# A change to a kernel

A Trainium2 kernel in raw Bass. Each change is traced through the code before it is run; then its result is given, and at the end why.

## The inputs

The reference program's inputs, by name, type and shape:

~~~text
x: float32 [3125, 256]
src: int32 [50000]
dst: int32 [50000]
edge_weight1: float32 [50000, 1]
L0_gnn_mW1: float32 [513, 256]
L0_gnn_mb1: float32 [256]
L0_gnn_ln_g: float32 [256]
L0_gnn_ln_b: float32 [256]
L0_gnn_mW2: float32 [256, 256]
L0_gnn_mb2: float32 [256]
L0_gnn_uW1: float32 [512, 256]
L0_gnn_ub1: float32 [256]
L0_gnn_uW2: float32 [256, 256]
L0_gnn_ub2: float32 [256]
L0_mix_Wqkv: float32 [1536, 256]
L0_mix_Wout: float32 [256, 512]
L0_mix_bout: float32 [256]
L0_ffn_gamma: float32 [256]
L0_ffn_beta: float32 [256]
L0_ffn_Wr: float32 [256, 8]
L0_ffn_br: float32 [8]
L0_ffn_W1: float32 [8, 256, 512]
L0_ffn_b1: float32 [8, 512]
L0_ffn_W2: float32 [8, 512, 256]
L0_ffn_b2: float32 [8, 256]
~~~

## The kernel

This version passes the check below. Parts that the changes do not touch are left out, as marked.

~~~python
import concourse.bass as bass
from concourse import mybir
from contextlib import ExitStack
F32 = mybir.dt.float32
F32R = mybir.dt.float32r
F16 = mybir.dt.float16
I32 = mybir.dt.int32
U32 = mybir.dt.uint32
U16 = mybir.dt.uint16
ALU = mybir.AluOpType
ACT = mybir.ActivationFunctionType
AX = mybir.AxisListType
EPS = 1e-5
ROUND = 12582912.0
RSQRT_MAGIC = 1597463007
class Steps:
    def __init__(self, engine, semaphore):
        self.engine, self.semaphore, self.count, self.turns = engine, semaphore, 0, None
    def did(self, instruction):
        instruction.then_inc(self.semaphore, 1)
        self.count += 1
    def join(self):
        self.engine.wait_ge(self.semaphore, self.count if self.turns is None else self.turns + self.count)
    def enter(self, index, first, per_turn):
        self.turns, self.start, self.per_turn = (index - first) * per_turn, self.count, per_turn
    def leave(self, trips):
        assert self.count - self.start == self.per_turn, (self.count, self.start)
        self.turns, self.count = None, self.start + self.per_turn * trips
def gps_layer(nc, x, src, dst, edge_weight1, mW1, mb1, ln_g, ln_b, mW2, mb2, uW1, ub1, uW2, ub2,
              Wqkv, Wout, bout, gamma, beta, Wr, br, W1, b1, W2, b2, out):
    N, D = x.shape
    E = src.shape[0]
    NP = 125
    NB = N // NP
    EC = E // NP
    KD = D // 128
    G = 2
    UE = 128 * G
    TURN = 6
    UNITS = -(-((E + NB * (UE - 1)) // UE) // TURN) * TURN
    TILES = UNITS * G
    HD = 64
    NQ = Wqkv.shape[0] // 3
    HEADS = NQ // HD
    QC = NQ // 128
    NE, _, HID = W1.shape
    HC = HID // 128
    TOPK = 2
    SLOT_TILES = (TOPK * N + NE * 127) // 128
    KT = TOPK * NB
    assert NP * NB == N and NP * EC == E and SLOT_TILES % 2 == 0 and D == 256
    dst_table = nc.dram_tensor("dst_table", [N, D], F32).ap()
    sorted_edges = nc.dram_tensor("sorted_edges", [128 * TILES, 4], F32).ap()
    expert_in = nc.dram_tensor("expert_in", [SLOT_TILES * 128, D], F32).ap()
    expert_out = nc.dram_tensor("expert_out", [SLOT_TILES * 128, D], F32).ap()
    ctx = ExitStack()
    with ctx:
        def sem(name):
            return ctx.enter_context(nc.semaphore(name))
        base = (nc.sbuf_base + 31) // 32 * 32
        place, size_of, filled, cursor = {}, {}, {}, [base]
        def region(name, size):
            place[name], size_of[name], filled[name] = cursor[0], size, 0
            cursor[0] += (size + 31) // 32 * 32
        def at(name, shape, dt, owner, byte=0):
            return nc.alloc_sbuf_tensor_at(name, shape, dt, offset=place[owner] + byte)
        def nbytes(shape, dt):
            n = {F16: 2, U16: 2}.get(dt, 4)
            for k in shape[1:]:
                n *= k
            return (n + 31) // 32 * 32
        def inside(name, shape, dt, owner):
            t = at(name, shape, dt, owner, filled[owner])
            filled[owner] += nbytes(shape, dt)
            assert filled[owner] <= size_of[owner], (owner, name, filled[owner])
            return t
        NODE = NB * D * 4
# ... lines 78 to 87 left out
        ctx.enter_context(nc.sbuf_tensor("arena", [128, (cursor[0] - base) // 4], F32))
        res = at("res_t", [128, NB, D], F32, "res")
        xn = at("xn_t", [128, NB, D], F32, "blocks")
        agg = at("agg_t", [128, NB, D], F32, "blocks")
# ... lines 92 to 94 left out
        recs = at("recs_t", [128, TILES, 4], F32, "edges")
# ... lines 96 to 109 left out
        defaults = at("defaults_t", [128, TILES // 12, 4], F32, "blocks", 20480)
# ... lines 111 to 120 left out
        dst_row = at("dst_row_t", [128, TURN, G, D], F32, "work")
        msg1 = at("msg1_t", [128, 3, G, D], F32, "work", 12288)
        hotT = at("hotT_t", [128, 2, UE], F32R, "work", 18432)
        msg1n = at("msg1n_t", [128, 2, G, D], F32, "work", 20480)
        msg1T = at("msg1T_t", [128, 2, KD, UE], F32, "work", 24576)
        msg2 = at("msg2_t", [128, 2, G, D], F32, "work", 28672)
# ... lines 127 to 142 left out
        w2c_raw = w("w2c_raw", [128, KD, D])
        w2c = w("w2c", [128, KD, D])
        hot = at("hot_t", [128, TURN, G, 128], F32, "weights", filled["weights"])
# ... lines 146 to 162 left out
        iota = s("iota", [128, 256])
        earlier = s("earlier", [128, 128])
        ones = s("ones", [128, 128])
# ... lines 166 to 186 left out
        unit_blk = s("unit_blk", [1, UNITS], I32)
# ... lines 188 to 191 left out
        stage_idx = s("stage_idx", [128, G * TURN], I32)
        stage_row = s("stage_row", [128, G * TURN])
        fence = s("fence", [1, TURN])
        est = s("est", [128, TURN, G, 6])
        emv = s("emv", [128, TURN, G, 2])
        nw_v = s("nw_v", [128, 2, G])
        nw_y = s("nw_y", [128, TURN, G])
        nw_t = s("nw_t", [128, 2, G])
        nw_i = s("nw_i", [128, 2, G], I32)
# ... lines 201 to 221 left out
        ps = ctx.enter_context(nc.psum_tensor("ps", [128, 8, 512], F32))
        def bank(b, n=512, rows=128, first=0):
            return ps[0:rows, b, first:first + n]
        edges_in, x_in, mw1_in, bw_in = sem("edges_in"), sem("x_in"), sem("mw1_in"), sem("bw_in")
        wmix_in, small_in, upd_w_in, uw1_in = sem("wmix_in"), sem("small_in"), sem("upd_w_in"), sem("uw1_in")
        defaults_out, zeros_out, recs_in, b2row_in = sem("defaults_out"), sem("zeros_out"), sem("recs_in"), sem("b2row_in")
# ... lines 228 to 231 left out
        rowcnt_ok, counts_ps, pos_ok, units_ok = sem("rowcnt_ok"), sem("counts_ps"), sem("pos_ok"), sem("units_ok")
        scattered = [sem(f"scattered{h}") for h in range(2)]
        var_ok, sd_ok, xn_ok, xnT_ps, xnT_sb = sem("var_ok"), sem("sd_ok"), sem("xn_ok"), sem("xnT_ps"), sem("xnT_sb")
        pads_ok, tab_ps, tab_sb, dst_sb = sem("pads_ok"), sem("tab_ps"), sem("tab_sb"), sem("dst_sb")
# ... lines 236 to 240 left out
        row_in = [sem(f"row_in{k}") for k in range(TURN)]
        hot_ready, hotT_ps, hotT_sb, pre_ps, pre_sb, msg1_sb, msg1n_sb = (sem(n) for n in (
            "hot_ready", "hotT_ps", "hotT_sb", "pre_ps", "pre_sb", "msg1_sb", "msg1n_sb"))
        msg1T_ps, msg1T_sb, msg2_ps, msg2_sb, sum_ps, sum_sb = (sem(n) for n in (
# ... lines 245 to 258 left out
        N_CONST, N_FILL = 5, 2
        N_DST = [(NB + 1) // 2, NB // 2]
        SMALL = 9
        CH = [list(range(t, min(t + 4, NB))) for t in range(0, NB, 4)]
        LAST = UNITS + 5
        def here(m, count):
            return not isinstance(m, int) or 0 <= m < count
        def steps(engine, body, first, last, trips_lo, trips_hi, turn):
            for n in range(first, turn * trips_lo):
                body(n, n % turn)
            with engine.Fori(trips_lo, trips_hi) as i:
                for k in range(turn):
                    body(turn * i + k, k)
            for n in range(turn * trips_hi, last):
                body(n, n % turn)
        def after(engine, semaphore, count):
            if not isinstance(count, int) or count > 0:
                engine.wait_ge(semaphore, count)
        block = ctx.enter_context(nc.Block())
        @block.sync
        def _(sp):
# ... lines 280 to 290 left out
            sp.dma_start(bw[1:2, :], mW1[2 * D:2 * D + 1, :]).then_inc(bw_in, 16)
            sp.dma_start(w2c_raw[:], mW2.rearrange("(k p) n -> p k n", p=128)).then_inc(small_in, 16)
            with nc.allow_non_contiguous_dma("vectors of 256 values, one value a partition"):
                for t, v in ((g_col, ln_g), (b_col, ln_b), (ub1_col, ub1), (gamma_col, gamma), (beta_col, beta)):
# ... lines 295 to 302 left out
            reps = 12
            sp.dma_start(sorted_edges.rearrange("(p a b) f -> p a (b f)", p=128, a=reps),
                         defaults[:].rearrange("p b f -> p (b f)").unsqueeze(1)
                         .broadcast_to([128, reps, TILES // 12 * 4])).then_inc(defaults_out, 16)
            reps = SLOT_TILES * D // 2048
            sp.dma_start(expert_in.rearrange("(p s) d -> p (s d)", p=128).rearrange("p (a b) -> p a b", a=reps),
                         zero_rows[:].unsqueeze(1).broadcast_to([128, reps, 2048])).then_inc(zeros_out, 16)
            sp.wait_ge(b2_hl, 1)
            sp.dma_start(b2pair[1:2, :], b2lo[:]).then_inc(b2row_in, 16)
# ... lines 312 to 331 left out
            def load_slots(m, k):
                if here(m, SLOT_TILES):
                    after(sp, sxT_ps, m - 3)
                    sp.dma_start(slot_x[k % 4][:], expert_in[bass.ts(m, 128), :]).then_inc(slot_in[k % 4], 16)
            def slots_step(n, k):
                load_slots(n + 3, k + 3)
                if here(n, SLOT_TILES):
                    sp.wait_ge(sy_sb, n + 1)
                    sp.dma_start(expert_out[bass.ts(n, 128), :], slot_y[k % 2][:]).then_inc(slot_out[k % 2], 16)
# ... lines 341 to 347 left out
        def _(pool):
# ... lines 349 to 370 left out
            def carry_wait(k):
                st.did(pool.tensor_tensor(fence[:, k:k + 1], eps_col[0:1, :], eps_col[0:1, :], ALU.add))
            def scatter_group(i):
                for h in range(2):
                    after(pool, scattered[h], i * 128)
                    st.did(pool.tensor_copy(scat_idx[0:NP, h, :], pos_i[0:NP, bass.ds(16 * i + 8 * h, 8)]))
                    st.did(pool.tensor_copy(scat_rec[0:NP, h], rec_sb[0:NP, bass.ds(16 * i + 8 * h, 8), :]))
                    st.join()
                    carry_wait(h)
                    for c in range(8):
                        pool.indirect_dma_start(
                            out=sorted_edges, out_offset=bass.IndirectOffsetOnAxis(scat_idx[0:NP, h, c:c + 1], 0),
                            in_=scat_rec[0:NP, h, c, :], in_offset=None).then_inc(scattered[h], 16)
            scatter_group(0)
            with pool.Fori(1, EC // 16) as i:
                st.enter(i, 1, 6)
                scatter_group(i)
            st.leave(EC // 16 - 1)
            pool.wait_ge(recs_in, 16)
            pool.wait_ge(mixG_sb, KD)
            for i in range(2):
                pool.wait_ge(dst_out[i], 16 * N_DST[i])
            st.did(pool.memset(hot[:], 0.0))
            st.join()
            def edge_group(i):
                for k in range(TURN):
                    after(pool, row_in[k], 32 * i)
                after(pool, hot_ready, 3 * TURN * i)
                st.did(pool.tensor_copy(stage_idx[:], recs[:, bass.ds(G * TURN * i, G * TURN), 0]))
                st.did(pool.tensor_copy(stage_row[:], recs[:, bass.ds(G * TURN * i, G * TURN), 1]))
                st.join()
                for k in range(TURN):
                    after(pool, pre_sb, TURN * (i - 1) + k + 1)
                    carry_wait(k)
                    for j in range(G):
                        pool.indirect_dma_start(
                            out=dst_row[:, k, j, :], out_offset=None, in_=dst_table,
                            in_offset=bass.IndirectOffsetOnAxis(stage_idx[:, 2 * k + j:2 * k + j + 1], 0))\
                            .then_inc(row_in[k], 16)
                    after(pool, sum_ps, TURN * (i - 1) + k + 1)
                    pool.tensor_tensor(hot[:, k, :, NP:NP + 2], recs[:, bass.ds(G * (TURN * i + k), G), 2:4],
                                       ones[:, 0:G * 2].rearrange("p (a b) -> p a b", a=G), ALU.mult)\
                        .then_inc(hot_ready, 1)
                    for j in range(G):
                        pool.tensor_scalar(hot[:, k, j, 0:NP], iota[:, 0:NP], stage_row[:, G * k + j:G * k + j + 1],
                                           None, ALU.is_equal).then_inc(hot_ready, 1)
# ... lines 417 to 439 left out
        def _(pe):
            def turn(out_, in_, rows):
                return pe.transpose(out_, in_, ident[0:rows, 0:rows])
# ... lines 443 to 463 left out
            def turn_xn(t):
                pe.wait_ge(xn_ok, t + 1)
                if t >= 2:
                    pe.wait_ge(xnT_sb, t - 1)
                for k in range(KD):
                    m = turn(bank(t % 2, NP, first=k * NP), xn[0:NP, t, k * 128:k * 128 + 128], NP)
                m.then_inc(xnT_ps, 1)
# ... lines 471 to 490 left out
            def dots(t):
                pe.wait_ge(kn_ok, t + 1)
                pe.wait_ge(v_sb, t + 1)
                for j in range(QC):
                    m = pe.matmul(bank(6, 128, first=128 * j), v_n[t % 2][0:NP, j * 128:j * 128 + 128],
                                  k_n[t % 2][0:NP, j * 128:j * 128 + 128], start=(t == 0 and j == 0), stop=(t == NB - 1),
                                  skip_group_check=True)
                m.then_inc(dots_ps, 1)
# ... lines 499 to 529 left out
            pe.wait_ge(mixG_sb, KD)
            pe.wait_ge(units_ok, 1)
            blocks_of = {}
            def edge_step(n, k):
                if here(n, UNITS):
                    blk = pe.value_load(unit_blk[0:1, bass.ts(n, 1)], min_val=0, max_val=NB - 1)
                    after(pe, hotT_sb, n + 1)
                    after(pe, pre_sb, n - 1)
                    for j in range(G):
                        for first, table in ((True, src_hi), (False, src_lo)):
                            m = pe.matmul(bank(1 + k % 2, D, first=j * D), hotT[:, k % 2, j * 128:j * 128 + 128],
                                          table[:, bass.ts(blk, 1), :].rearrange("p a n -> p (a n)"),
                                          start=first, stop=not first)
                    m.then_inc(pre_ps, 1)
                m_ = n + 1
                if here(m_, UNITS):
                    pe.wait_ge(hot_ready, 3 * m_ + 3)
                    after(pe, hotT_sb, m_)
                    for j in range(G):
                        m = turn(bank(0, 128, first=j * 128), hot[:, (k + 1) % TURN, j, :], 128)
                    m.then_inc(hotT_ps, 1)
                m_ = n - 3
                if here(m_, UNITS):
                    pe.wait_ge(msg1n_sb, m_ + 1)
                    after(pe, msg1T_sb, m_ - 1)
                    for c in range(KD):
                        for j in range(G):
                            m = turn(bank(3 + (k + 1) % 2, 128, first=c * UE + j * 128),
                                     msg1n[:, (k + 1) % 2, j, c * 128:c * 128 + 128], 128)
                    m.then_inc(msg1T_ps, 1)
                m_ = n - 4
                if here(m_, UNITS):
                    pe.wait_ge(msg2_sb, m_ + 1)
                    after(pe, sum_sb, m_)
                    for j in range(G):
                        m = pe.matmul(bank(7, D, rows=NP), hot[:, (k - 4) % TURN, j, 0:NP], msg2[:, k % 2, j, :],
                                      start=(j == 0), stop=(j == G - 1))
                    m.then_inc(sum_ps, 1)
                m_ = n - 3
                if here(m_, UNITS):
                    pe.wait_ge(msg1T_sb, m_ + 1)
                    after(pe, msg2_sb, m_ - 1)
                    for j in range(G):
                        o = bank(5 + (k + 1) % 2, D, first=j * D)
                        pe.matmul(o, ones2[:], b2row[:], start=True, stop=False)
                        for c in range(KD):
                            m = pe.matmul(o, msg1T[:, (k + 1) % 2, c, j * 128:j * 128 + 128], w2c[:, c, :],
                                          start=False, stop=(c == KD - 1))
                    m.then_inc(msg2_ps, 1)
            steps(pe, edge_step, -1, LAST, 1, UNITS // TURN - 1, TURN)
            pe.wait_ge(uw1_in, 16)
            pe.wait_ge(upd_w_in, 48)
            pe.wait_ge(sum_sb, UNITS)
            done = 0
            for c, blocks in enumerate(CH):
# ... lines 585 to 615 left out
            def turn_xm(t):
                pe.wait_ge(xm_ok, t + 1)
                if t >= 2:
                    pe.wait_ge(xmT_sb, t - 1)
                for k in range(KD):
                    m = turn(bank(t % 2, NP, first=k * NP), xm[0:NP, t, k * 128:k * 128 + 128], NP)
                m.then_inc(xmT_ps, 1)
# ... lines 623 to 677 left out
        def stage_dst(act, t):
            act.wait_ge(tab_ps, t + 1)
            if t >= 2:
                act.wait_ge(dst_out[t % 2], 16 * (t // 2))
            act.activation(dst_stage[t % 2][0:NP, :], bank(4 + t % 2, D, rows=NP), ACT.Copy).then_inc(dst_sb, 1)
        @block.scalar
        def _(act):
            A = act.activation
# ... lines 686 to 720 left out
            for c in range(KD):
                act.wait_ge(mixG_ps, c + 1)
                A(mixG[:, c, :], bank(2 + c, D), ACT.Copy, scale=1.0 / N).then_inc(mixG_sb, 1)
            def edge_step(n, k):
                m_ = n - 4
                if here(m_, UNITS):
                    act.wait_ge(msg2_ps, m_ + 1)
                    after(act, sum_ps, m_ - 1)
                    A(msg2[:, k % 2].rearrange("p j n -> p (j n)"), bank(5 + k % 2), ACT.Silu).then_inc(msg2_sb, 1)
                m_ = n + 1
                if here(m_, UNITS):
                    act.wait_ge(hotT_ps, m_ + 1)
                    after(act, pre_ps, m_ - 1)
                    A(hotT[:, (k + 1) % 2, :], bank(0, UE), ACT.Copy).then_inc(hotT_sb, 1)
                m_ = n - 3
                if here(m_, UNITS):
                    act.wait_ge(msg1T_ps, m_ + 1)
                    after(act, msg2_ps, m_ - 1)
                    A(msg1T[:, (k + 1) % 2].rearrange("p c n -> p (c n)"), bank(3 + (k + 1) % 2), ACT.Copy)\
                        .then_inc(msg1T_sb, 1)
                if here(n, UNITS):
                    act.wait_ge(pre_sb, n + 1)
                    v = msg1[:, k % 3].rearrange("p j n -> p (j n)")
                    A(v, v, ACT.Silu).then_inc(msg1_sb, 1)
            steps(act, edge_step, -1, LAST, 1, UNITS // TURN - 1, TURN)
            act.wait_ge(small_in, 16 * SMALL)
# ... lines 747 to 774 left out
            def slots_step(n, k):
                m_ = n + 1
                if here(m_, SLOT_TILES):
                    act.wait_ge(sxT_ps, m_ + 1)
                    after(act, sh_ps, m_ - 1)
                    for c in range(KD):
                        m = A(slot_xT[(k + 1) % 2][:, c, :], bank(0, 128, first=c * 128), ACT.Identity,
                              bias=beta_col[:, c:c + 1], scale=gamma_col[:, c:c + 1])
                    m.then_inc(sxT_sb, 1)
                if here(n, SLOT_TILES):
                    act.wait_ge(sh_pre, n + 1)
                    A(slot_h[k % 2][:], slot_h[k % 2][:], ACT.Gelu).then_inc(sh_sb, 1)
            steps(act, slots_step, -1, SLOT_TILES, 1, SLOT_TILES // 4 - 1, 4)
        @block.vector
        def _(dve):
            st = Steps(dve, dve_step)
            def step(ins):
                st.did(ins)
                st.join()
            R = slice(0, NP)
# ... lines 795 to 845 left out
            dve.memset(nw_y[:], 1.0).then_inc(units_ok, 1)
# ... lines 847 to 852 left out
            step(dve.tensor_copy(b2pair[0:1, :], b2row[0:1, :].bitcast(F32)))
            dve.tensor_tensor(b2lo[:], b2tmp[:], b2pair[0:1, :], ALU.subtract).then_inc(b2_hl, 1)
            dve.tensor_copy(ones2[:], ones2f[:]).then_inc(ones2_ok, 1)
            st.join()
            dve.memset(nw_t[:], 0.0).then_inc(w2c_ok, 1)
            step(dve.memset(xnT[:, :, :, NP:128], 0.0))
            dve.memset(nw_v[:], 0.0).then_inc(pads_ok, 1)
            dve.wait_ge(x_in, 16)
            def block_stats(t):
                step(dve.bn_stats(stats[R, t, :], res[R, t, :]))
                st.did(dve.bn_aggr(meanvar[R, t, :], stats[R, t, :]))
# ... lines 864 to 892 left out
            for t in range(NB):
# ... lines 894 to 905 left out
                dve.tensor_tensor(k_n[t % 2][R].rearrange("p (h d) -> p h d", d=HD),
                                  ps[R, b, :].rearrange("p (h d) -> p h d", d=HD),
                                  kv_rs[R].unsqueeze(2).broadcast_to([NP, HEADS, HD]), ALU.mult).then_inc(kn_ok, 1)
                st.did(dve.tensor_tensor(res[R, t, :], res[R, t, :], xn[R, t, :], ALU.add))
            dve.wait_ge(dots_ps, NB)
# ... lines 911 to 914 left out
            st.join()
            dve.memset(agg[:], 0.0).then_inc(diag_ok, 1)
            dve.wait_ge(diag_ok, 1)
            def rsqrt_pair(s):
                y = nw_y[:, s:s + 2, :]
                step(dve.tensor_scalar(nw_v[:], emv[:, s:s + 2, :, 1], EPS, None, ALU.add))
                step(dve.tensor_scalar(nw_i[:], nw_v[:].bitcast(I32), 1, None, ALU.logical_shift_right))
                step(dve.tensor_scalar(nw_i[:], nw_i[:], -1.0, float(RSQRT_MAGIC), ALU.mult, ALU.add))
                step(dve.tensor_copy(y, nw_i[:].bitcast(F32)))
                for _ in range(3):
                    step(dve.tensor_tensor(nw_t[:], y, y, ALU.mult))
                    step(dve.scalar_tensor_tensor(nw_t[:], nw_t[:], -0.5, nw_v[:], ALU.mult, ALU.mult))
                    step(dve.scalar_tensor_tensor(y, nw_t[:], 1.5, y, ALU.add, ALU.mult))
            def edge_step(n, k, turn_rows):
                if here(n, UNITS):
                    dve.wait_ge(pre_ps, n + 1)
                    dve.wait_ge(row_in[k], (n - k) // TURN * 32 + 32 if isinstance(n, int) else turn_rows)
                    after(dve, msg1n_sb, n - 2)
                    dve.tensor_tensor(msg1[:, k % 3].rearrange("p j n -> p (j n)"), bank(1 + k % 2),
                                      dst_row[:, k].rearrange("p j n -> p (j n)"), ALU.add).then_inc(pre_sb, 1)
                blk = None
                if here(n - 5, UNITS):
                    blk = dve.value_load(unit_blk[0:1, bass.ts(n - 5, 1)], min_val=0, max_val=NB - 1)
                m_ = n - 1
                kk = (k - 1) % TURN
                if here(m_, UNITS):
                    dve.wait_ge(msg1_sb, m_ + 1)
                    for j in range(G):
                        st.did(dve.bn_stats(est[:, kk, j, :], msg1[:, kk % 3, j, :]))
                    st.join()
                if here(n - 5, UNITS):
                    dve.wait_ge(sum_ps, n - 4)
                    after(dve, sum_sb, n - 5)
                    a = agg[0:NP, bass.ts(blk, 1), :].rearrange("p a n -> p (a n)")
                    dve.tensor_tensor(a, a, bank(7, D, rows=NP), ALU.add).then_inc(sum_sb, 1)
                if here(m_, UNITS):
                    for j in range(G):
                        st.did(dve.bn_aggr(emv[:, kk, j, :], est[:, kk, j, :]))
                    st.join()
                    if k % 2 == 0:
                        rsqrt_pair((k - 2) % TURN)
                m_ = n - 2
                kk = (k - 2) % TURN
                if here(m_, UNITS):
                    after(dve, msg1T_ps, m_ - 1)
                    for j in range(G):
                        m = dve.tensor_scalar(msg1n[:, k % 2, j, :], msg1[:, kk % 3, j, :], emv[:, kk, j, 0:1],
                                              nw_y[:, kk, j:j + 1], ALU.subtract, ALU.mult)
                        if j < G - 1:
                            st.did(m)
                    m.then_inc(msg1n_sb, 1)
            for n in range(-1, TURN):
                edge_step(n, n % TURN, 0)
            with dve.Fori(1, UNITS // TURN) as i:
                st.enter(i, 1, TURN * (2 * G + G - 1) + TURN // 2 * 13)
                for k in range(TURN):
                    edge_step(TURN * i + k, k, 32 * i + 32)
            st.leave(UNITS // TURN - 1)
            for n in range(UNITS, LAST):
                edge_step(n, n % TURN, 0)
            for t in range(NB):
                dve.wait_ge(upd_ps, t + 1)
                dve.tensor_tensor(res[R, t, :], res[R, t, :], bank(4 + t % 4, D, rows=NP), ALU.add).then_inc(x2_ok, 1)
                if t >= 1:
                    dve.wait_ge(x2_ok, t)
# ... lines 980 to 1083 left out
_INS = ['x', 'src', 'dst', 'edge_weight1', 'L0_gnn_mW1', 'L0_gnn_mb1', 'L0_gnn_ln_g', 'L0_gnn_ln_b', 'L0_gnn_mW2',
# ... lines 1085 to 1087 left out
def kernel(**inputs):
# ... lines 1089 to 1094 left out
    for name in _INS:
        a = _np.ascontiguousarray(inputs[name])
        arrays[f"in_{name}_dram"] = a
        args.append(nc.dram_tensor(f"in_{name}_dram", a.shape, _mybir.dt.from_np(a.dtype), kind="ExternalInput").ap())
    out = nc.dram_tensor("out_0_dram", inputs["x"].shape, _mybir.dt.float32, kind="ExternalOutput").ap()
# ... lines 1100 to 1103 left out
~~~

## The check

Each version is built for the chip and then run in the instruction-level simulator with its race detector on. The run must end, and the outputs must be finite and agree with the reference within bounds. A version can fail by a data race, a semaphore race, a deadlock, NaN or inf, wrong values, a read of memory that it has not written, or a refusal by the build. The simulator fills memory that was never written with NaN and refuses most reads of bytes that still belong to an earlier tile. The race detector takes semaphore waits and drains, with what follows from them, as order. Queue order serves between TensorE's matmuls and transposes, except in the row-tile case below; on another engine it does not order a compute instruction's write after an earlier compute instruction's read, whatever the distance. It also counts as data races, when nothing orders them, two engines on one PSUM bank and 32-partition quadrant, reads included; two matmuls from different row tiles of one tiling mode into one bank and quadrant; and two Pool instructions in which different Q7 cores both read or both write the same 16 partitions, the cores being counted from each operand's start partition. A wait on an engine's compute instruction covers its earlier compute instructions. Most reads of SBUF or PSUM bytes last written under another tensor's name are refused, padding included.

## Change 1, to the kernel above

~~~diff
--- before.py
+++ after.py
@@ -36,7 +36,7 @@
     KD = D // 128
     G = 2
     UE = 128 * G
-    TURN = 6
+    TURN = 10
     UNITS = -(-((E + NB * (UE - 1)) // UE) // TURN) * TURN
     TILES = UNITS * G
     HD = 64
@@ -48,6 +48,7 @@
     TOPK = 2
     SLOT_TILES = (TOPK * N + NE * 127) // 128
     KT = TOPK * NB
+    HR = NP + 2
     assert NP * NB == N and NP * EC == E and SLOT_TILES % 2 == 0 and D == 256
     dst_table = nc.dram_tensor("dst_table", [N, D], F32).ap()
     sorted_edges = nc.dram_tensor("sorted_edges", [128 * TILES, 4], F32).ap()
@@ -107,7 +108,7 @@
         d2_r = at("d2_r_t", [128, EC], F32R, "blocks", 16384)
         d2_f = at("d2_f_t", [128, EC], F32, "blocks", 18432)
         unit_le = at("unit_le_t", [1, UNITS, NB], F16, "work")
-        defaults = at("defaults_t", [128, TILES // 12, 4], F32, "blocks", 20480)
+        defaults = at("defaults_t", [128, TILES // 10, 4], F32, "blocks", 20480)
         bias_bc = at("bias_bc_t", [128, D], F32, "work", 32768)
         bout_bc = at("bout_bc_t", [128, D], F32, "work", 33792)
         unit_f = at("unit_f_t", [1, UNITS], F32, "work", 16384)
@@ -118,12 +119,11 @@
         k_n = [at(f"k_n{i}", [128, NQ], F32, "work", 6144 + 2048 * i) for i in range(2)]
         v_n = [at(f"v_n{i}", [128, NQ], F32, "work", 10240 + 2048 * i) for i in range(2)]
         zero_rows = at("zero_rows_t", [128, 2048], F32, "src_lo")
-        dst_row = at("dst_row_t", [128, TURN, G, D], F32, "work")
-        msg1 = at("msg1_t", [128, 3, G, D], F32, "work", 12288)
-        hotT = at("hotT_t", [128, 2, UE], F32R, "work", 18432)
-        msg1n = at("msg1n_t", [128, 2, G, D], F32, "work", 20480)
-        msg1T = at("msg1T_t", [128, 2, KD, UE], F32, "work", 24576)
-        msg2 = at("msg2_t", [128, 2, G, D], F32, "work", 28672)
+        msg1 = at("msg1_t", [128, TURN, G, D], F32, "work")
+        hotT = at("hotT_t", [128, 2, UE], F32R, "work", 20480)
+        msg1n = at("msg1n_t", [128, 2, G, D], F32, "work", 22528)
+        msg1T = at("msg1T_t", [128, 2, KD, UE], F32, "work", 26624)
+        msg2 = at("msg2_t", [128, 2, G, D], F32, "work", 30720)
         aggT = [at(f"aggT{i}", [128, KD, 4, NP], F32, "work", 4096 * i) for i in range(2)]
         hidT = [at(f"hidT{i}", [128, KD, 4, NP], F32, "work", 8192 + 4096 * i) for i in range(2)]
         xm = at("xm_t", [128, NB, D], F32, "work")
@@ -189,15 +189,20 @@
         kv_rs = s("kv_rs", [128, HEADS])
         wmean = s("wmean", [128, KD * 2 * HEADS])
         scat_idx = s("scat_idx", [128, 2, 8], I32)
-        stage_idx = s("stage_idx", [128, G * TURN], I32)
-        stage_row = s("stage_row", [128, G * TURN])
+        stage_idx = s("stage_idx", [128, 2, TURN], I32)
         fence = s("fence", [1, TURN])
-        est = s("est", [128, TURN, G, 6])
-        emv = s("emv", [128, TURN, G, 2])
-        nw_v = s("nw_v", [128, 2, G])
-        nw_y = s("nw_y", [128, TURN, G])
         nw_t = s("nw_t", [128, 2, G])
-        nw_i = s("nw_i", [128, 2, G], I32)
+        place["w2c_raw"], size_of["w2c_raw"], filled["w2c_raw"] = place["weights"] + 4096, 2048, 0
+        e = lambda n, sh, t=F32: inside(n, sh, t, "w2c_raw")
+        est = e("est", [128, TURN, G, 6])
+        emv = e("emv", [128, TURN, G, 2])
+        nw_y = e("nw_y", [128, TURN, G])
+        nw_b = e("nw_b", [128, TURN, G])
+        nw_v = e("nw_v", [128, 2, G])
+        nw_s = e("nw_s", [128, 2, G])
+        nw_1 = e("nw_1", [128, 2, G])
+        nw_2 = e("nw_2", [128, 2, G])
+        nw_i = e("nw_i", [128, 2, G], I32)
         hot_k = at("hot_k", [128, NE, KT], F32, "edges")
         hot_c = at("hot_c", [128, NE, KT], F32, "edges", 1600)
         hot_p = at("hot_p", [128, NE, KT], F32, "edges", 3200)
@@ -241,6 +246,7 @@
         row_in = [sem(f"row_in{k}") for k in range(TURN)]
         hot_ready, hotT_ps, hotT_sb, pre_ps, pre_sb, msg1_sb, msg1n_sb = (sem(n) for n in (
             "hot_ready", "hotT_ps", "hotT_sb", "pre_ps", "pre_sb", "msg1_sb", "msg1n_sb"))
+        rstd_ok, newton_step = sem("rstd_ok"), sem("newton_step")
         msg1T_ps, msg1T_sb, msg2_ps, msg2_sb, sum_ps, sum_sb = (sem(n) for n in (
             "msg1T_ps", "msg1T_sb", "msg2_ps", "msg2_sb", "sum_ps", "sum_sb"))
         aggT_ps, aggT_sb, hid_ps, hid_sb, upd_ps, x2_ok = (sem(n) for n in (
@@ -260,7 +266,7 @@
         N_DST = [(NB + 1) // 2, NB // 2]
         SMALL = 9
         CH = [list(range(t, min(t + 4, NB))) for t in range(0, NB, 4)]
-        LAST = UNITS + 5
+        LAST = UNITS + 8
         def here(m, count):
             return not isinstance(m, int) or 0 <= m < count
         def steps(engine, body, first, last, trips_lo, trips_hi, turn):
@@ -274,6 +280,13 @@
         def after(engine, semaphore, count):
             if not isinstance(count, int) or count > 0:
                 engine.wait_ge(semaphore, count)
+        def load_blocks(engine, blk, first, k):
+            if k in (0, 4, 8) and here(first, UNITS):
+                count = min(4, TURN - k)
+                _, values = nc.values_load_multi_w_load_instructions(
+                    unit_blk[0:1, bass.ds(first, count)], engines=[engine], min_val=0, max_val=NB - 1)
+                for j in range(count):
+                    blk[k + j] = values[j]
         block = ctx.enter_context(nc.Block())
         @block.sync
         def _(sp):
@@ -300,10 +313,10 @@
             sp.dma_start(bout_bc[:], bout.partition_broadcast(128)).then_inc(upd_w_in, 16)
             sp.dma_start(uw2_sb[:], uW2.rearrange("(k p) n -> p k n", p=128)).then_inc(upd_w_in, 16)
             sp.wait_ge(fills, N_FILL)
-            reps = 12
+            reps = 10
             sp.dma_start(sorted_edges.rearrange("(p a b) f -> p a (b f)", p=128, a=reps),
                          defaults[:].rearrange("p b f -> p (b f)").unsqueeze(1)
-                         .broadcast_to([128, reps, TILES // 12 * 4])).then_inc(defaults_out, 16)
+                         .broadcast_to([128, reps, TILES // 10 * 4])).then_inc(defaults_out, 16)
             reps = SLOT_TILES * D // 2048
             sp.dma_start(expert_in.rearrange("(p s) d -> p (s d)", p=128).rearrange("p (a b) -> p a b", a=reps),
                          zero_rows[:].unsqueeze(1).broadcast_to([128, reps, 2048])).then_inc(zeros_out, 16)
@@ -390,30 +403,24 @@
             pool.wait_ge(mixG_sb, KD)
             for i in range(2):
                 pool.wait_ge(dst_out[i], 16 * N_DST[i])
-            st.did(pool.memset(hot[:], 0.0))
-            st.join()
+            HALF = TURN // 2
             def edge_group(i):
                 for k in range(TURN):
-                    after(pool, row_in[k], 32 * i)
-                after(pool, hot_ready, 3 * TURN * i)
-                st.did(pool.tensor_copy(stage_idx[:], recs[:, bass.ds(G * TURN * i, G * TURN), 0]))
-                st.did(pool.tensor_copy(stage_row[:], recs[:, bass.ds(G * TURN * i, G * TURN), 1]))
-                st.join()
-                for k in range(TURN):
-                    after(pool, pre_sb, TURN * (i - 1) + k + 1)
+                    half = k // HALF
+                    if k % HALF == 0:
+                        for q in range(k, k + HALF):
+                            after(pool, row_in[q], 32 * i)
+                        st.did(pool.tensor_copy(stage_idx[:, half, :],
+                                                recs[:, bass.ds(G * (TURN * i + k), TURN), 0]))
+                        st.join()
+                    after(pool, msg1n_sb, TURN * (i - 1) + k + 1)
                     carry_wait(k)
                     for j in range(G):
+                        q = G * (k % HALF) + j
                         pool.indirect_dma_start(
-                            out=dst_row[:, k, j, :], out_offset=None, in_=dst_table,
-                            in_offset=bass.IndirectOffsetOnAxis(stage_idx[:, 2 * k + j:2 * k + j + 1], 0))\
+                            out=msg1[:, k, j, :], out_offset=None, in_=dst_table,
+                            in_offset=bass.IndirectOffsetOnAxis(stage_idx[:, half, q:q + 1], 0))\
                             .then_inc(row_in[k], 16)
-                    after(pool, sum_ps, TURN * (i - 1) + k + 1)
-                    pool.tensor_tensor(hot[:, k, :, NP:NP + 2], recs[:, bass.ds(G * (TURN * i + k), G), 2:4],
-                                       ones[:, 0:G * 2].rearrange("p (a b) -> p a b", a=G), ALU.mult)\
-                        .then_inc(hot_ready, 1)
-                    for j in range(G):
-                        pool.tensor_scalar(hot[:, k, j, 0:NP], iota[:, 0:NP], stage_row[:, G * k + j:G * k + j + 1],
-                                           None, ALU.is_equal).then_inc(hot_ready, 1)
             edge_group(0)
             with pool.Fori(1, UNITS // TURN) as i:
                 st.enter(i, 1, 2 + TURN)
@@ -529,54 +536,54 @@
             pe.wait_ge(w2c_ok, 1)
             pe.wait_ge(mixG_sb, KD)
             pe.wait_ge(units_ok, 1)
-            blocks_of = {}
+            blk = {}
             def edge_step(n, k):
+                load_blocks(mybir.EngineType.PE, blk, n, k)
                 if here(n, UNITS):
-                    blk = pe.value_load(unit_blk[0:1, bass.ts(n, 1)], min_val=0, max_val=NB - 1)
                     after(pe, hotT_sb, n + 1)
                     after(pe, pre_sb, n - 1)
                     for j in range(G):
                         for first, table in ((True, src_hi), (False, src_lo)):
-                            m = pe.matmul(bank(1 + k % 2, D, first=j * D), hotT[:, k % 2, j * 128:j * 128 + 128],
-                                          table[:, bass.ts(blk, 1), :].rearrange("p a n -> p (a n)"),
+                            m = pe.matmul(bank(1 + k % 2, D, first=j * D), hotT[0:HR, k % 2, j * 128:j * 128 + 128],
+                                          table[0:HR, bass.ts(blk[k], 1), :].rearrange("p a n -> p (a n)"),
                                           start=first, stop=not first)
                     m.then_inc(pre_ps, 1)
-                m_ = n + 1
-                if here(m_, UNITS):
-                    pe.wait_ge(hot_ready, 3 * m_ + 3)
-                    after(pe, hotT_sb, m_)
-                    for j in range(G):
-                        m = turn(bank(0, 128, first=j * 128), hot[:, (k + 1) % TURN, j, :], 128)
-                    m.then_inc(hotT_ps, 1)
-                m_ = n - 3
+                m_ = n - 6
                 if here(m_, UNITS):
                     pe.wait_ge(msg1n_sb, m_ + 1)
                     after(pe, msg1T_sb, m_ - 1)
                     for c in range(KD):
                         for j in range(G):
-                            m = turn(bank(3 + (k + 1) % 2, 128, first=c * UE + j * 128),
-                                     msg1n[:, (k + 1) % 2, j, c * 128:c * 128 + 128], 128)
+                            m = turn(bank(3 + k % 2, 128, first=c * UE + j * 128),
+                                     msg1n[:, k % 2, j, c * 128:c * 128 + 128], 128)
                     m.then_inc(msg1T_ps, 1)
-                m_ = n - 4
+                m_ = n + 1
+                if here(m_, UNITS):
+                    pe.wait_ge(hot_ready, 2 * m_ + 2)
+                    after(pe, hotT_sb, m_)
+                    for j in range(G):
+                        m = turn(bank(0, 128, rows=HR, first=j * 128), hot[:, (k + 1) % TURN, j, 0:HR], 128)
+                    m.then_inc(hotT_ps, 1)
+                m_ = n - 7
                 if here(m_, UNITS):
                     pe.wait_ge(msg2_sb, m_ + 1)
                     after(pe, sum_sb, m_)
                     for j in range(G):
-                        m = pe.matmul(bank(7, D, rows=NP), hot[:, (k - 4) % TURN, j, 0:NP], msg2[:, k % 2, j, :],
+                        m = pe.matmul(bank(7, D, rows=NP), hot[:, (k - 7) % TURN, j, 0:NP], msg2[:, (k + 1) % 2, j, :],
                                       start=(j == 0), stop=(j == G - 1))
                     m.then_inc(sum_ps, 1)
-                m_ = n - 3
+                m_ = n - 6
                 if here(m_, UNITS):
                     pe.wait_ge(msg1T_sb, m_ + 1)
                     after(pe, msg2_sb, m_ - 1)
                     for j in range(G):
-                        o = bank(5 + (k + 1) % 2, D, first=j * D)
+                        o = bank(5 + k % 2, D, first=j * D)
                         pe.matmul(o, ones2[:], b2row[:], start=True, stop=False)
                         for c in range(KD):
-                            m = pe.matmul(o, msg1T[:, (k + 1) % 2, c, j * 128:j * 128 + 128], w2c[:, c, :],
+                            m = pe.matmul(o, msg1T[:, k % 2, c, j * 128:j * 128 + 128], w2c[:, c, :],
                                           start=False, stop=(c == KD - 1))
                     m.then_inc(msg2_ps, 1)
-            steps(pe, edge_step, -1, LAST, 1, UNITS // TURN - 1, TURN)
+            steps(pe, edge_step, -2, LAST, 1, UNITS // TURN - 1, TURN)
             pe.wait_ge(uw1_in, 16)
             pe.wait_ge(upd_w_in, 48)
             pe.wait_ge(sum_sb, UNITS)
@@ -722,27 +729,45 @@
                 act.wait_ge(mixG_ps, c + 1)
                 A(mixG[:, c, :], bank(2 + c, D), ACT.Copy, scale=1.0 / N).then_inc(mixG_sb, 1)
             def edge_step(n, k):
-                m_ = n - 4
+                m_ = n - 7
                 if here(m_, UNITS):
                     act.wait_ge(msg2_ps, m_ + 1)
                     after(act, sum_ps, m_ - 1)
-                    A(msg2[:, k % 2].rearrange("p j n -> p (j n)"), bank(5 + k % 2), ACT.Silu).then_inc(msg2_sb, 1)
+                    A(msg2[:, (k + 1) % 2].rearrange("p j n -> p (j n)"), bank(5 + (k + 1) % 2), ACT.Silu)\
+                        .then_inc(msg2_sb, 1)
+                m_ = n - 6
+                if here(m_, UNITS):
+                    act.wait_ge(msg1T_ps, m_ + 1)
+                    after(act, msg2_ps, m_ - 1)
+                    A(msg1T[:, k % 2].rearrange("p c n -> p (c n)"), bank(3 + k % 2), ACT.Copy)\
+                        .then_inc(msg1T_sb, 1)
                 m_ = n + 1
                 if here(m_, UNITS):
                     act.wait_ge(hotT_ps, m_ + 1)
                     after(act, pre_ps, m_ - 1)
-                    A(hotT[:, (k + 1) % 2, :], bank(0, UE), ACT.Copy).then_inc(hotT_sb, 1)
-                m_ = n - 3
-                if here(m_, UNITS):
-                    act.wait_ge(msg1T_ps, m_ + 1)
-                    after(act, msg2_ps, m_ - 1)
-                    A(msg1T[:, (k + 1) % 2].rearrange("p c n -> p (c n)"), bank(3 + (k + 1) % 2), ACT.Copy)\
-                        .then_inc(msg1T_sb, 1)
+                    A(hotT[0:HR, (k + 1) % 2, :], bank(0, UE, rows=HR), ACT.Copy).then_inc(hotT_sb, 1)
+                m_ = n - 5
+                kk = (k - 5) % TURN
+                if here(m_, UNITS):
+                    act.wait_ge(rstd_ok, m_ // 2 + 1 if isinstance(m_, int) else pairs + (k - 5) // 2 + 1)
+                    after(act, msg1T_ps, m_ - 1)
+                    for j in range(G):
+                        m = A(msg1n[:, (k + 1) % 2, j, :], msg1[:, kk, j, :], ACT.Identity,
+                              bias=nw_b[:, kk, j:j + 1], scale=nw_y[:, kk, j:j + 1])
+                    m.then_inc(msg1n_sb, 1)
                 if here(n, UNITS):
                     act.wait_ge(pre_sb, n + 1)
-                    v = msg1[:, k % 3].rearrange("p j n -> p (j n)")
+                    v = msg1[:, k].rearrange("p j n -> p (j n)")
                     A(v, v, ACT.Silu).then_inc(msg1_sb, 1)
-            steps(act, edge_step, -1, LAST, 1, UNITS // TURN - 1, TURN)
+            pairs = 0
+            for n in range(-2, TURN):
+                edge_step(n, n % TURN)
+            with act.Fori(1, UNITS // TURN - 1) as i:
+                pairs = TURN // 2 * i
+                for k in range(TURN):
+                    edge_step(TURN * i + k, k)
+            for n in range(UNITS - TURN, LAST):
+                edge_step(n, n % TURN)
             act.wait_ge(small_in, 16 * SMALL)
             for c, blocks in enumerate(CH):
                 nb = len(blocks)
@@ -843,7 +868,7 @@
             step(dve.tensor_scalar(unit_f[:], unit_f[:], float(NB - 1), None, ALU.min))
             step(dve.tensor_copy(unit_blk[:], unit_f[:]))
             step(dve.tensor_copy(unit_f[:], unit_blk[:]))
-            dve.memset(nw_y[:], 1.0).then_inc(units_ok, 1)
+            dve.memset(nw_t[:], 1.0).then_inc(units_ok, 1)
             dve.wait_ge(small_in, 16 * SMALL)
             for k in range(KD):
                 st.did(dve.tensor_scalar(w2c[:, k, :], w2c_raw[:, k, :], g_col[:, k:k + 1], None, ALU.mult))
@@ -856,7 +881,7 @@
             st.join()
             dve.memset(nw_t[:], 0.0).then_inc(w2c_ok, 1)
             step(dve.memset(xnT[:, :, :, NP:128], 0.0))
-            dve.memset(nw_v[:], 0.0).then_inc(pads_ok, 1)
+            dve.memset(nw_t[:], 0.0).then_inc(pads_ok, 1)
             dve.wait_ge(x_in, 16)
             def block_stats(t):
                 step(dve.bn_stats(stats[R, t, :], res[R, t, :]))
@@ -915,63 +940,89 @@
             st.join()
             dve.memset(agg[:], 0.0).then_inc(diag_ok, 1)
             dve.wait_ge(diag_ok, 1)
-            def rsqrt_pair(s):
-                y = nw_y[:, s:s + 2, :]
-                step(dve.tensor_scalar(nw_v[:], emv[:, s:s + 2, :, 1], EPS, None, ALU.add))
-                step(dve.tensor_scalar(nw_i[:], nw_v[:].bitcast(I32), 1, None, ALU.logical_shift_right))
-                step(dve.tensor_scalar(nw_i[:], nw_i[:], -1.0, float(RSQRT_MAGIC), ALU.mult, ALU.add))
-                step(dve.tensor_copy(y, nw_i[:].bitcast(F32)))
-                for _ in range(3):
-                    step(dve.tensor_tensor(nw_t[:], y, y, ALU.mult))
-                    step(dve.scalar_tensor_tensor(nw_t[:], nw_t[:], -0.5, nw_v[:], ALU.mult, ALU.mult))
-                    step(dve.scalar_tensor_tensor(y, nw_t[:], 1.5, y, ALU.add, ALU.mult))
+            blk = {}
+            nw = Steps(dve, newton_step)
+            def rstd_step(q, s, pair_exists):
+                if not pair_exists:
+                    return
+                nw.join()
+                y = (nw_i[:].bitcast(F32), nw_1[:], nw_2[:], nw_y[:, s:s + 2, :])
+                r, part = divmod(q - 3, 3)
+                if q == 0:
+                    m = dve.tensor_scalar(nw_v[:], emv[:, s:s + 2, :, 1], EPS, None, ALU.add)
+                elif q == 1:
+                    m = dve.tensor_scalar(nw_i[:], nw_v[:].bitcast(I32), 1, None, ALU.logical_shift_right)
+                elif q == 2:
+                    m = dve.tensor_scalar(nw_i[:], nw_i[:], -1.0, float(RSQRT_MAGIC), ALU.mult, ALU.add)
+                elif q == 12:
+                    m = dve.scalar_tensor_tensor(nw_b[:, s:s + 2, :], emv[:, s:s + 2, :, 0], -1.0, y[3],
+                                                 ALU.mult, ALU.mult)
+                    m.then_inc(rstd_ok, 1)
+                    return
+                elif part == 0:
+                    m = dve.tensor_tensor(nw_s[:], y[r], y[r], ALU.mult)
+                elif part == 1:
+                    m = dve.scalar_tensor_tensor(nw_s[:], nw_s[:], -0.5, nw_v[:], ALU.mult, ALU.mult)
+                else:
+                    m = dve.scalar_tensor_tensor(y[r + 1], nw_s[:], 1.5, y[r], ALU.add, ALU.mult)
+                nw.did(m)
             def edge_step(n, k, turn_rows):
+                behind = 3 if k % 2 else 4
+                first_q = 1 if k % 2 else 7
+                pair_on = here(n - behind, UNITS)
+                slot = (k - behind) % TURN
+                load_blocks(mybir.EngineType.DVE, blk, n - 8, k)
+                m_ = n - 8
+                if here(m_, UNITS):
+                    dve.wait_ge(sum_ps, m_ + 1)
+                    after(dve, sum_sb, m_)
+                    a = agg[0:NP, bass.ts(blk[k], 1), :].rearrange("p a n -> p (a n)")
+                    dve.tensor_tensor(a, a, bank(7, D, rows=NP), ALU.add).then_inc(sum_sb, 1)
+                rstd_step(first_q, slot, pair_on)
+                m_ = n + 2
+                kk = (k + 2) % TURN
+                if here(m_, UNITS):
+                    after(dve, sum_ps, m_ - TURN + 1)
+                    r = recs[:, bass.ds(G * m_, G), :]
+                    dve.tensor_tensor(hot[:, kk, :, 0:NP], iota[:, 0:NP].unsqueeze(1).broadcast_to([128, G, NP]),
+                                      r[:, :, 1:2].broadcast_to([128, G, NP]), ALU.is_equal).then_inc(hot_ready, 1)
+                    dve.tensor_copy(hot[:, kk, :, NP:HR], r[:, :, 2:4]).then_inc(hot_ready, 1)
+                rstd_step(first_q + 1, slot, pair_on)
                 if here(n, UNITS):
                     dve.wait_ge(pre_ps, n + 1)
-                    dve.wait_ge(row_in[k], (n - k) // TURN * 32 + 32 if isinstance(n, int) else turn_rows)
-                    after(dve, msg1n_sb, n - 2)
-                    dve.tensor_tensor(msg1[:, k % 3].rearrange("p j n -> p (j n)"), bank(1 + k % 2),
-                                      dst_row[:, k].rearrange("p j n -> p (j n)"), ALU.add).then_inc(pre_sb, 1)
-                blk = None
-                if here(n - 5, UNITS):
-                    blk = dve.value_load(unit_blk[0:1, bass.ts(n - 5, 1)], min_val=0, max_val=NB - 1)
+                    dve.wait_ge(row_in[k], turn_rows)
+                    v = msg1[:, k].rearrange("p j n -> p (j n)")
+                    dve.tensor_tensor(v, bank(1 + k % 2), v, ALU.add).then_inc(pre_sb, 1)
+                rstd_step(first_q + 2, slot, pair_on)
                 m_ = n - 1
                 kk = (k - 1) % TURN
                 if here(m_, UNITS):
                     dve.wait_ge(msg1_sb, m_ + 1)
-                    for j in range(G):
-                        st.did(dve.bn_stats(est[:, kk, j, :], msg1[:, kk % 3, j, :]))
+                    st.did(dve.bn_stats(est[:, kk, 0, :], msg1[:, kk, 0, :]))
+                rstd_step(first_q + 3, slot, pair_on)
+                if here(m_, UNITS):
+                    st.did(dve.bn_stats(est[:, kk, 1, :], msg1[:, kk, 1, :]))
+                rstd_step(first_q + 4, slot, pair_on)
+                if here(m_, UNITS):
                     st.join()
-                if here(n - 5, UNITS):
-                    dve.wait_ge(sum_ps, n - 4)
-                    after(dve, sum_sb, n - 5)
-                    a = agg[0:NP, bass.ts(blk, 1), :].rearrange("p a n -> p (a n)")
-                    dve.tensor_tensor(a, a, bank(7, D, rows=NP), ALU.add).then_inc(sum_sb, 1)
+                rstd_step(first_q + 5, slot, pair_on)
                 if here(m_, UNITS):
                     for j in range(G):
                         st.did(dve.bn_aggr(emv[:, kk, j, :], est[:, kk, j, :]))
-                    st.join()
                     if k % 2 == 0:
-                        rsqrt_pair((k - 2) % TURN)
-                m_ = n - 2
-                kk = (k - 2) % TURN
-                if here(m_, UNITS):
-                    after(dve, msg1T_ps, m_ - 1)
-                    for j in range(G):
-                        m = dve.tensor_scalar(msg1n[:, k % 2, j, :], msg1[:, kk % 3, j, :], emv[:, kk, j, 0:1],
-                                              nw_y[:, kk, j:j + 1], ALU.subtract, ALU.mult)
-                        if j < G - 1:
-                            st.did(m)
-                    m.then_inc(msg1n_sb, 1)
-            for n in range(-1, TURN):
-                edge_step(n, n % TURN, 0)
-            with dve.Fori(1, UNITS // TURN) as i:
-                st.enter(i, 1, TURN * (2 * G + G - 1) + TURN // 2 * 13)
+                        st.join()
+                        rstd_step(0, (k - 2) % TURN, True)
+            for n in range(-2, TURN):
+                edge_step(n, n % TURN, 32)
+            with dve.Fori(1, UNITS // TURN - 1) as i:
+                st.enter(i, 1, TURN * 2 * G)
+                nw.enter(i, 1, TURN // 2 * 12)
                 for k in range(TURN):
                     edge_step(TURN * i + k, k, 32 * i + 32)
-            st.leave(UNITS // TURN - 1)
-            for n in range(UNITS, LAST):
-                edge_step(n, n % TURN, 0)
+            st.leave(UNITS // TURN - 2)
+            nw.leave(UNITS // TURN - 2)
+            for n in range(UNITS - TURN, LAST):
+                edge_step(n, n % TURN, 32 * (n // TURN) + 32)
             for t in range(NB):
                 dve.wait_ge(upd_ps, t + 1)
                 dve.tensor_tensor(res[R, t, :], res[R, t, :], bank(4 + t % 4, D, rows=NP), ALU.add).then_inc(x2_ok, 1)
~~~

### Trace

1. The diff, hunk by hunk.
 - TURN 6→10 and HR=127. UNITS becomes a multiple of 10, and `defaults`/`reps` go 12→10.
 - `work`: `dst_row` goes; `msg1` becomes ten slots at 0; hotT, msg1n, msg1T and msg2 move.
 - `stage_idx` [128,2,10], `stage_row` gone; `est`, `emv` and the `nw_*` other than `nw_t` are placed over `w2c_raw`.
 - Semaphores `rstd_ok`, `newton_step`; LAST=UNITS+8; `load_blocks`.
 - Pool: no `hot` memset and no `hot` writes; gathers go into `msg1`.
 - PE: lags 6 and 7, HR rows. ACT: msg1n normalisation and `pairs`.
 - DVE: spare memsets go to `nw_t`, Newton steps are interleaved, and `hot` is built here from `recs`.

2. Bytes in `work`. msg1 is 10·2·256·4 = 20480, hotT 2048 to 22528, msg1n 4096 to 26624, msg1T 4096 to 30720, msg2 4096 to 34816. `bias_bc` (32768) and `bout_bc` (33792) now lie under msg2. The first msg2 write follows pre_ps and pre_sb of unit 0, and pre_sb follows DVE's `dve.wait_ge(diag_ok, 1)`, so earlier DVE reads are covered. Later readers are not printed. The norm scratch: 480+160+96+96+5·32 = 992 of 2048 bytes. `w2c_raw` is read by DVE before a join, and every scratch tensor is written under its new name before it is read.

3. `defaults`: TILES = 2·UNITS is a multiple of 20, so 10 repetitions of TILES/10 records cover 128·TILES rows exactly.

4. Gathers. For turn i, slot k, Pool waits `msg1n_sb` ≥ 10(i−1)+k+1, so the unit ten earlier is normalised. bn_stats of that unit precedes msg1n through `rstd_ok`. Index staging: half 0 covers k=0..4 and waits row_in[0..4] ≥ 32i before the overwrite; TURN=10 tiles equal G·HALF. Pool counts 2+10 per turn, which matches `st.enter(i, 1, 2 + TURN)`. DVE waits row_in[k] ≥ 32i+32 and the next increments need msg1n of this unit, so no other increments can meet that wait. These agree.

5. Lags and parity. PE at step n makes pre of n, transposes msg1n of n−6, hotT of n+1, sum of n−7, msg2 of n−6. Unit n−6 has the parity of k, matching `msg1n[:, k % 2` and bank 3+k%2. ACT's msg2 is n−7 with (k+1)%2 and bank 5+(k+1)%2. ACT's msg1n is n−5 with (k+1)%2. The sum reads `hot[:, (k - 7) % TURN`. All match.

6. Newton schedule. Pair 0,1: q0 at n=2, q1..6 at n=3 (behind 3, slot 0), q7..12 at n=4 (behind 4, slot 0), before q0 of pair 2,3 later in n=4. Counted steps per pair: 12, hence 60 per turn, equal to TURN//2·12. `st`: 4 per step, 40 per turn, equal to TURN·2·G. Each stage joins the previous one, so nw_s and nw_i are safe. ACT's wait at n=10i+k is 5i+(k−5)//2+1; for i=1, k=0: unit 5, pair 2, value 5−3+1=3. Correct. At the end, n=UNITS+2 finishes the last pair, and n=UNITS+4 normalises unit UNITS−1.

7. Does the loop deadlock? ACT step n (odd) needs q12 from DVE step n−1, which waits msg1_sb of unit n−2, done in ACT step n−2. DVE step n−1 also needs pre_ps of n−1, which needs hotT of n−1 from ACT step n−2. Its sum of n−9 comes from PE step n−2, needing msg2 from ACT step n−2. PE step n needs msg1n of n−6 from ACT step n−1. Each of these chains leads back to an earlier step, so they close no cycle.

8. Block values. DVE at k=8 of the prologue loads units 0,1 into blk[8], blk[9]; at n=10 loads 2..5, at n=14 loads 6..9. The last load, n=UNITS+4, covers UNITS−4..UNITS−1. In range. PE likewise.

9. HR rows. Transposes write 127 rows, ACT copies 127, and the matmul contracts 127 on both sides. Column 127 of `hot`, no longer zeroed, is never read. The sum uses 0:NP. The removed memset leaves no unwritten read.

10. In the printed lines `nw_t` takes three memsets; joined DVE instructions lie between each two (`st.join()` and `step(dve.memset(xnT...`), so the writes are ordered.

11. `hot` on DVE. Reuse: `after(dve, sum_ps, m_ - TURN + 1)` covers the unit ten earlier, and PE waits `hot_ready` 2m+2, two increments a unit. The operands are both SBUF from partition 0, legal for VectorE.

12. Who orders DVE's new read `r = recs[:, bass.ds(G * m_, G), :]` after the load of `recs`? The printed wait for that DMA is Pool's `pool.wait_ge(recs_in, 16)`. DVE at n=−2 reads tiles 0,1, at n=−1 tiles 2,3, and at n=0 tiles 4,5. Before them DVE has waited dots_ps and diag_ok, which come from the attention path. The first link from Pool to DVE that follows Pool's `recs_in` wait is `dve.wait_ge(row_in[k], turn_rows)` at n=0, placed after three `hot` builds. The old reader was Pool, after its own wait; the diff moves the read and adds no wait. The Trainium skill's DMA page states that only the full completion semaphore shows that data has landed. So in the printed lines units 0..2 read `recs` with nothing ordering them after the DMA. DVE lines 795–845, 847–852, 864–892, 894–905 and 911–914 are left out and could hold a wait on `recs_in`; nothing printed there would have needed one before.

13. Does `hot` also lose an order as a write? Pool first wrote it after `pool.wait_ge(mixG_sb, KD)`. DVE now writes slot 0 after diag_ok only, while PE may still compute mixG. `hot` lies in `weights` after w2c and grows by 4096 bytes. Whether a matrix that mixG reads lies there is in the left-out tables, so this is a second suspicion of the same kind.

14. Weighing. Counts, parities, slots, lags and waits inside the edge pipeline agree. The riskiest access is DVE's read of `recs` at n=−2, for which no printed line gives an order after `recs_in`; the early write of `hot` ranks second. Forecast: a data race on `recs` between its load DMA and DVE, unless an unseen DVE wait covers it.

Verdict before the run: it fails with a data race (chance of passing: 36 in 100).

### Result

The version read memory that it had not written, or went out of bounds.

~~~text
RuntimeError: Attempt to read data for sbuf tensor recs_t_55 (id: 13) accessed memory that's potentially conflicting with
  - rec_sb_t_56 (line 67, 
~~~

## Trying a fix

Step 12 found it: `recs_t_55` (id 13) is the tensor being read, `rec_sb_t_56` the tile in conflict at line 67, where the message is cut. DVE needs its own `recs_in` wait. Step 13's early `hot` write likewise lost Pool's `mixG_sb` wait.

~~~diff
--- before.py
+++ after.py
@@ -943,4 +943,6 @@
             blk = {}
             nw = Steps(dve, newton_step)
+            dve.wait_ge(recs_in, 16)
+            dve.wait_ge(mixG_sb, KD)
             def rstd_step(q, s, pair_exists):
                 if not pair_exists:
~~~

Both waits precede the first `hot` build, so every DVE read of `recs` follows the full load and every `hot` write follows what Pool's memset followed. Neither changes a step count. A deadlock is unlikely, since DVE has already signalled `diag_ok` and Pool needs the same two counts before its first gather. The remaining risk is a hidden fault in left-out lines, chiefly later readers of `bias_bc` and `bout_bc` under the moved `msg2`. Chance of passing: 77 in 100.

The patched version passed the check.

The run confirms that the two DVE waits together stop the refused read; it was not run on a chip. By the printed code `dve.wait_ge(recs_in, 16)` is the wait that orders the reads of `recs`, though the load itself stands in left-out lines. That `hot` needs `dve.wait_ge(mixG_sb, KD)` is a guess at left-out lines, so that wait may order more than is needed. The memset also followed Pool's waits on `dst_out`, which the patch does not repeat on DVE. No part of the change is undone.

## Why change 1 failed

The rule that decides is the check's: most reads of SBUF or PSUM bytes last written under another tensor's name are refused. Before the change, Pool did the printed reads of `recs`, in program order after `pool.wait_ge(recs_in, 16)`. A chip could go wrong too (not run): the Trainium skill's DMA page says that only the full semaphore increment shows that data has landed, so early reads could take stale indices and weights.

The trace in hindsight. Step 12 found the missing wait. Step 14 then named it "a data race on `recs`": it took the fault for a race and never asked what the bytes hold at n = -2.

Pool waits for `recs_in` only after scattering all `EC // 16` groups, so `recs` is likely filled from the scattered data, and a reader that comes earlier finds bytes last written as `rec_sb`, the tile that the message names. The check refuses such a read.

Step 13's suspicion about `hot` stays open. The refusal stopped the first run, the printed part of its message does not name `hot`, and the patched version adds both waits at once, so neither run shows whether the early write was a fault.

The counts in steps 3 to 8, recounted, hold.

To carry over. When a read of a DMA-loaded buffer moves to another engine, look, before that engine's first read, for a wait that follows from the load's full count, either on the load's own semaphore or on one raised after another engine's wait for it; if there is none, ask what the bytes hold then, since a read before the load may be refused as another tensor's data rather than reported as a race.
